# A change to a kernel

A Trainium2 kernel in raw Bass. Each change is traced through the code before it is run; then its result is given, and at the end why.

## The inputs

From the reference program:

~~~python
kernel_name = 'mk_flamingo_gated_d1_seqx_r4_42acc5'
~~~

The reference program's inputs, by name, type and shape:

~~~text
x: float32 [4, 512, 512]
ctx_1024: float32 [4, 512, 256]
g_xattn: float32 [1]
g_ffn: float32 [1]
L0_xattn_in_proj_w: float32 [512, 256]
L0_xattn_conv_w: float32 [512, 1, 4]
L0_xattn_conv_b: float32 [512]
L0_xattn_x_proj_w: float32 [48, 512]
L0_xattn_dt_proj_w: float32 [512, 16]
L0_xattn_dt_proj_b: float32 [512]
L0_xattn_A_log: float32 [512, 16]
L0_xattn_D: float32 [512]
L0_ffn_w_gate: float32 [2048, 512]
L0_ffn_w_up: float32 [2048, 512]
L0_ffn_w_down: float32 [512, 2048]
~~~

## The kernel

This version passes the check below.

~~~python
from contextlib import ExitStack
import concourse.bass as bass
from concourse import mybir
F32 = mybir.dt.float32
BF16 = mybir.dt.bfloat16
FP8 = mybir.dt.float8e4
ALU = mybir.AluOpType
ACT = mybir.ActivationFunctionType
AX = mybir.AxisListType.X
P = 128
BATCH, L, D = 4, 512, 512
DC = 256
NS = 16
RANK = 16
TAPS = 4
F = 2048
NT = D // P
UNITS = BATCH * NT
KC = DC // P
NPROJ = RANK + 2 * NS
GW = 256
FC = F // GW
FK = F // P
WCH = 2048
NW = D * F // P // WCH
LN_EPS, RMS_EPS, Q_EPS = 1e-5, 1e-6, 1e-5
MAGIC = 1.5 * 2.0 ** 23
CH = 2
NCH = NS // CH
NDB = 4
NPR = 4
DK = 3
VE, RR, NMR, M2, REC, XS, CS, CC, SS, MSQ, RH, F1, M3, REC2, FAC, OSC, MH = range(17)
LEAD = 32
class Chain:
    def __init__(self, eng, sem, base, lead=0, apart=None):
        self.eng, self.sem, self.at, self.apart = eng, sem, base + lead, apart
    def do(self, ins):
        ins.then_inc(self.sem, 1)
        self.at = self.at + 1
    def settle(self):
        self.eng.wait_ge(self.sem, self.at)
        if self.apart is not None and not isinstance(self.at, int):
            self.apart(self.eng)
    def step(self, ins):
        self.do(ins)
        self.settle()
def build(nc, x, ctxT, g_x, g_f, w_in, w_conv, b_conv, w_xp, w_dt, b_dt, a_log, d_skip, w_gate, w_up, w_down,
          b_rows, out):
    with ExitStack() as stack:
        def sb(name, shape, dt=F32):
            return stack.enter_context(nc.sbuf_tensor(name, shape, dt))
        def ps(name, shape, dt=F32):
            return stack.enter_context(nc.psum_tensor(name, shape, dt))
        def sem(name):
            return stack.enter_context(nc.semaphore(name))
        dt_all = sb("dt_all", [P, UNITS, L])
        x1 = dt_all[:, :, :].rearrange("p s (t c) -> p s t c", t=NT)
        u2_all = sb("u2_all", [P, UNITS, L])
        wq_gu = sb("wq_gu", [P, NT, FC, 2, GW], FP8)
        wq_dn = sb("wq_dn", [P, FK, D], FP8)
        ident = sb("ident", [P, P])
        ident_b = sb("ident_b", [P, P], BF16)
        ones = sb("ones", [P, P])
        neg_half = sb("neg_half", [P, UNITS])
        a_raw = sb("a_raw", [P, NT, NS])
        a_neg = sb("a_neg", [P, UNITS, NS])
        d_raw = sb("d_raw", [P, NT])
        d_half = sb("d_half", [P, UNITS])
        gates = sb("gates", [P, 2])
        tgate = sb("tgate", [P, 2])
        w_sum = sb("w_sum", [P, 3 * NW])
        w_mean = sb("w_mean", [P, 3])
        w_inv = sb("w_inv", [P, 3])
        k_gate = sb("k_gate", [P, 1])
        k_prod = sb("k_prod", [P, 1])
        k_out = sb("k_out", [P, 1])
        z_mv = sb("z_mv", [P, UNITS, 2])
        z_rstd = sb("z_rstd", [P, UNITS])
        z_nmr = sb("z_nmr", [P, UNITS])
        xdT = sb("xdT", [P, BATCH, NT, NPROJ])
        c_cur = sb("c_cur", [P, NT, NS])
        zn = sb("zn", [P, L])
        zt = sb("zt", [P, L])
        szT = sb("szT", [P, NT * P])
        st_x = sb("st_x", [P, UNITS, 6])
        w_xp_sb = sb("w_xp_sb", [P, NT, NPROJ])
        w_cv = sb("w_cv", [P, NT, TAPS])
        b_cv = sb("b_cv", [P, NT])
        b_bc = sb("b_bc", [P, NS, L])
        area_f = sb("area_f", [P, NW * WCH])
        area_s = sb("area_s", [P, 10752])
        def carve(area, at, cols, dt=F32):
            v = area[:, at:at + cols]
            return v if dt == F32 else v.bitcast(dt)
        h_buf = carve(area_f, 0, F)
        hq = carve(area_f, 2048, F // 2, BF16)
        hqT = carve(area_f, 3072, F // 2, BF16).rearrange("p (k t) -> p k t", t=P)
        t_buf = [carve(area_f, 4096 + GW * i, GW) for i in range(2)]
        xn = carve(area_f, 5120, D)
        xq = carve(area_f, 5632, D // 2, BF16)
        xqT = carve(area_f, 5888, D // 2, BF16).rearrange("p (k t) -> p k t", t=P)
        o_buf = [carve(area_f, 6144 + D * i, D) for i in range(2)]
        st6 = carve(area_f, 7168, 6)
        mv = carve(area_f, 7176, 2)
        sm = carve(area_f, 7184, 32)
        db = [carve(area_s, 1024 * i, 1024).rearrange("p (n l) -> p n l", n=CH) for i in range(NDB)]
        h_st = [carve(area_s, 4096 + L * i, L) for i in range(2)]
        p_st = [carve(area_s, 5120 + L * i, L) for i in range(NPR)]
        du = [carve(area_s, 7168 + L * i, L) for i in range(2)]
        du_skip = carve(area_s, 8192, L)
        xz = [carve(area_s, 8704 + L * i, L) for i in range(2)]
        xr = [carve(area_s, 9728 + L * i, L) for i in range(2)]
        stage = [b_bc[:, :, :].rearrange("p n l -> p (n l)"), area_f[:, :], area_f[:, :]]
        ctx_sb = carve(area_s, 0, 4096).rearrange("p (k b l) -> p k b l", k=KC, b=BATCH)
        xc = [carve(area_s, 4096 + L * i, L) for i in range(NT)]
        xb = [carve(area_s, 8704 + L * i, L) for i in range(NT)]
        th = [zn[:, :], zt[:, :], szT[:, :], carve(area_s, 7680, L)]
        w_in_sb = carve(area_s, 6144, 1024).rearrange("p (k e) -> p k e", k=KC)
        w_dt_sb = carve(area_s, 7168, 512)
        xd = carve(area_s, 7680, 512)
        dtl = carve(area_s, 8192, 512)
        l_buf = [carve(area_s, L * i, L) for i in range(NT)]
        d_buf = [carve(area_s, L * (NT + i), L) for i in range(NT)]
        pA = ps("pA", [P, 2, 512])
        pC = ps("pC", [P, 2, 512])
        pY = ps("pY", [P, 512])
        pG = [ps("pG0", [P, 512]), ps("pG1", [P, 512])]
        pT = ps("pT", [P, 512])
        pTb = pT[:, :].bitcast(BF16)
        px = [pA[:, 0, :], pA[:, 1, :], pC[:, 0, :], pC[:, 1, :]]
        pv = [pG[0][:, :], pG[1][:, :], pA[:, 0, :], pA[:, 1, :]]
        names = """tick c_small c_ctx c_x c_w c_bst c_g0 c_g1 c_g2
                   k_const k_acc k_tap k_conv k_th k_u k_px k_xdp k_xd k_tr k_xdT k_v k_av k_e k_ln k_d1 k_mx k_c k_dt
                   k_st k_zs k_a
                   k_abs k_ws k_wm k_p1 k_p2 k_p3
                   d_xz0 d_xz1 d_xr0 d_xr1 d_bbc0 d_bbc1 d_bbc2 d_bbc3 d_out0 d_out1
                   s_ccur s_exp s_dbu s_scan s_mul s_cb s_ytr s_du s_skip s_zn s_zt s_sz s_szp s_szT s_y s_x1
                   f_bn f_rr f_nm f_xn f_xs f_xm f_xq f_xqp f_xqT f_gu f_t f_a f_h f_sq f_mh f_rh f_hs f_hm f_hq
                   f_hqp f_hqT f_dn f_o""".split()
        S = {n: sem(n) for n in names}
        prime_by = {
            "sp": "c_bst d_out0 d_out1",
            "pe": "s_cb s_ytr s_szp k_tr",
            "gp": "s_dbu s_x1 s_sz k_conv",
            "act": "s_zn s_szT f_hqT k_xd k_xdT",
            "dve": "k_tap k_u k_mx k_dt s_scan s_mul s_y f_h f_o f_xq f_hq f_nm f_hs",
        }
        primed = " ".join(prime_by.values()).split()
        block = stack.enter_context(nc.Block())
        def alone(eng):
            eng.sem_inc(S["tick"], 1)
        def w(eng, name, value):
            if isinstance(value, int) and value <= 0:
                return
            eng.wait_ge(S[name], value + (LEAD if name in primed else 0))
            if not isinstance(value, int) and eng is nc.gpsimd:
                alone(eng)
        def prime(eng, text):
            for name in text.split():
                eng.sem_inc(S[name], LEAD)
        def chain(eng, name, base):
            return Chain(eng, S[name], base, LEAD if name in primed else 0)
        def inc(ins, name):
            ins.then_inc(S[name], 1)
        def phase1_done(eng):
            w(eng, "k_dt", UNITS)
            w(eng, "k_p3", NW)
        def ternary(m, c):
            return wq_gu[:, c, :, m, :] if m < 2 else wq_dn[:, NT * c:NT * c + NT, :]
        def as_ternary(m, v):
            return v.rearrange("p (c f) -> p c f", f=GW if m < 2 else D)
        def raw(m, c):
            return stage[m][:, c * WCH:(c + 1) * WCH] if isinstance(c, int) else stage[m][:, bass.ds(c * WCH, WCH)]
        abs_out = wq_dn[:, 0:2 * NT, :].rearrange("p k d -> p (k d)").bitcast(BF16)
        W_STEPS = {
            0: {0: [("sum", 1)], 1: [("mean", 1)], **{4 + 2 * c: [("p1", (1, c))] for c in range(NW)}},
            1: {2 * c: [("p3", (1, c))] for c in range(NW)},
            2: {**{1 + 2 * c: [("abs", (2, c))] for c in range(NW)}, 10: [("sum", 2)], 12: [("mean", 2)]},
            3: {**{2 * c: [("p1", (2, c))] for c in range(NW)}, **{8 + 2 * c: [("p3", (2, c))] for c in range(NW)}},
        }
        for s, c in [(0, c) for c in range(NW)]:
            W_STEPS[0].setdefault(6 + 2 * c, []).append(("p2", (1, c)))
            W_STEPS[3].setdefault(3 + 2 * c, []).append(("p2", (2, c)))
        def merged(s, slots, tables):
            steps = {}
            for t in tables:
                for n, fs in t.items():
                    steps.setdefault(n, []).extend(fs)
            if isinstance(s, int):
                for n, fs in W_STEPS.get(s, {}).items():
                    for name, arg in fs:
                        if name in slots:
                            steps.setdefault(n, []).append(lambda f=slots[name], a=arg: f(a))
            return steps
        @block.sync
        def _(sp):
            prime(sp, prime_by["sp"])
            for b in range(BATCH):
                sp.dma_start(ctx_sb[:, :, b, :], ctxT[b].rearrange("(k p) l -> p k l", p=P)).then_inc(S["c_ctx"], 16)
                if b == 0:
                    sp.dma_start(w_in_sb, w_in.rearrange("(k p) e -> p k e", p=P)).then_inc(S["c_small"], 16)
                    sp.dma_start(w_cv[:, :, :], w_conv).then_inc(S["c_small"], 16)
                    sp.dma_start(b_cv[:, :], b_conv).then_inc(S["c_small"], 16)
            sp.dma_start(stage[0].rearrange("p (k f) -> p k f", k=NT), w_gate.rearrange("(k p) f -> p k f", p=P)).then_inc(S["c_g0"], 16)
            one = lambda v: v.rearrange("(a n) -> a n", a=1)
            for dst, src in ((w_xp_sb[:, :, :], w_xp.rearrange("(t p) n -> p t n", p=P)), (w_dt_sb[0:RANK, :], w_dt),
                             (w_dt_sb[RANK:RANK + 1, :], one(b_dt)), (a_raw[:, :, :], a_log), (d_raw[:, :], d_skip),
                             (gates[:, 0:1], one(g_x).partition_broadcast(P)), (gates[:, 1:2], one(g_f).partition_broadcast(P))):
                sp.dma_start(dst, src).then_inc(S["c_w"], 16)
            sp.dma_start(dt_all[:, :, :], x.rearrange("b (t p) f -> p (b t) f", p=P)).then_inc(S["c_x"], 16)
            sp.dma_start(stage[1].rearrange("p (k f) -> p k f", k=NT), w_up.rearrange("(k p) f -> p k f", p=P)).then_inc(S["c_g1"], 16)
            with sp.Fori(0, BATCH) as b:
                w(sp, "k_xd", 2 * b + 2)
                sp.dma_start(b_rows[bass.ds(b, 1), :, :].rearrange("a n l -> (a n) l"), xd[RANK:RANK + NS, :]).then_inc(S["c_bst"], 16)
            phase1_done(sp)
            w(sp, "c_bst", 16 * BATCH)
            def at(t, b):
                return t[b] if isinstance(b, int) else t[bass.ds(b, 1)].rearrange("a l d -> (a l) d")
            def load_unit(r, k):
                s = NT * r + k
                w(sp, "s_zn", s - 1)
                w(sp, "s_x1", s - 1)
                xb, t, j = at(x, r), k % NT, k % 2
                sp.dma_start(xz[j], xb[t * P:(t + 1) * P, :]).then_inc(S[f"d_xz{j}"], 16)
                sp.dma_start(xr[j].rearrange("p (t c) -> p t c", t=NT),
                             xb[:, t * P:(t + 1) * P].rearrange("(t p) c -> p t c", p=P)).then_inc(S[f"d_xr{j}"], 16)
            def load_b(r):
                for q in range(4):
                    if not (isinstance(r, int) and r == 0):
                        w(sp, "s_dbu", (r * NT - 1) * NCH + 2 * q + 2)
                    sp.dma_start(b_bc[:, 4 * q:4 * q + 4, :], at(b_rows, r)[4 * q:4 * q + 4, :].partition_broadcast(P)).then_inc(S[f"d_bbc{q}"], 16)
            def store(r, k):
                t = NT * r + k
                if isinstance(t, int) and t < 0:
                    return
                while k < 0:
                    r, k = r - 1, k + NT
                w(sp, "f_o", t + 1)
                sp.dma_start(at(out, r)[k * P:(k + 1) * P, :], o_buf[k % 2]).then_inc(S[f"d_out{k % 2}"], 16)
            def span(r):
                for k in range(-1, NT - 1):
                    load_unit(r, k + 1)
                    if k == -1:
                        load_b(r)
                    store(r, k - 5)
            load_b(0)
            load_unit(0, 0)
            load_unit(0, 1)
            load_unit(0, 2)
            w(sp, "k_p3", 2 * NW)
            sp.dma_start(stage[2].rearrange("p (k d) -> p k d", k=FK), w_down.rearrange("(k p) d -> p k d", p=P)).then_inc(S["c_g2"], 16)
            load_unit(0, 3)
            span(1)
            with sp.Fori(2, BATCH) as r:
                span(r)
            for k in range(-2, NT):
                store(BATCH - 1, k)
            for j in range(2):
                w(sp, f"d_out{j}", 16 * UNITS // 2)
        @block.tensor
        def _(pe):
            prime(pe, prime_by["pe"])
            w(pe, "k_const", 6)
            w(pe, "c_small", 48)
            w(pe, "c_ctx", 16 * BATCH)
            with pe.Fori(0, BATCH) as b:
                for t in range(NT):
                    w(pe, "k_tap", 4 * (2 * b + t // 2) - 4)
                    for k in range(KC):
                        mm = pe.matmul(px[t], w_in_sb[:, k, t * P:(t + 1) * P],
                                       ctx_sb[:, k, bass.ds(b, 1), :].rearrange("p a l -> p (a l)"),
                                       start=(k == 0), stop=(k == KC - 1))
                    inc(mm, "k_px")
            def w_total(m):
                w(pe, "k_abs", NW * m + NW)
                bank = (pC[:, 0, :], pG[1][:, :], pG[0][:, :])[m]
                inc(pe.matmul(bank[:, 0:NW], ones[:, :], w_sum[:, NW * m:NW * m + NW], start=True, stop=True), "k_ws")
            w_total(0)
            w(pe, "c_w", 7 * 16)
            with pe.Fori(0, BATCH) as b:
                w(pe, "k_u", NT * b + NT)
                for k in range(NT):
                    mm = pe.matmul(pY[0:NPROJ, :], w_xp_sb[:, k, :], _row(u2_all, b * NT + k), start=(k == 0), stop=(k == NT - 1))
                inc(mm, "k_xdp")
                w(pe, "k_xd", 2 * b + 2)
                alone(pe)
                for k in range(NT):
                    mm = pe.transpose(pT[:, k * NPROJ:(k + 1) * NPROJ], xd[0:NPROJ, k * P:(k + 1) * P], ident[0:NPROJ, 0:NPROJ])
                inc(mm, "k_tr")
                for t in range(NT):
                    i = b * NT + t
                    w(pe, "k_mx", i - 3)
                    inc(pe.matmul(pv[t], w_dt_sb[0:RANK + 1, t * P:(t + 1) * P], dtl[0:RANK + 1, :],
                                  start=True, stop=True), "k_v")
            phase1_done(pe)
            def c_bcast(s, n):
                if n == 0:
                    w(pe, "s_ccur", s + 1)
                w(pe, "s_mul", s * NS + n - 1)
                for k in range(NT):
                    mm = pe.transpose(pC[:, n % 2, k * P:(k + 1) * P], c_cur[:, k, n:n + 1].to_broadcast([P, P]), ident[:, :])
                inc(mm, "s_cb")
            def y_sum(n, src):
                for k in range(NT):
                    mm = pe.matmul(pY[:, k * P:(k + 1) * P], src[:, k * P:(k + 1) * P], ident[:, :], is_transpose=True,
                                   start=(n == 0 and k == 0), stop=(n == NS and k == NT - 1), skip_group_check=True)
                inc(mm, "s_ytr")
            def z_transpose(s, done):
                w(pe, "s_sz", s + 1)
                w(pe, "f_o", done)
                for i, src in enumerate((zt, zn)):
                    for k in range(NT):
                        mm = pe.matmul(pT[:, k * P:(k + 1) * P], src[:, k * P:(k + 1) * P], ident[:, :], is_transpose=True,
                                       start=(i == 0 and k == 0), stop=(i == 1 and k == NT - 1), skip_group_check=True)
                inc(mm, "s_szp")
            def first_half(t, scans):
                def xq_tr():
                    w(pe, "f_xq", t + 1)
                    w(pe, "s_szT", scans)
                    w(pe, "f_o", t - 1)
                    for k in range(NT):
                        mm = pe.transpose(pTb[:, k * P:(k + 1) * P], xq[:, k * P:(k + 1) * P], ident_b[:, :])
                    inc(mm, "f_xqp")
                def gate_up(c):
                    if c == 0:
                        w(pe, "f_xqT", t + 1)
                    w(pe, "f_h", FC * t + c - 1)
                    alone(pe)
                    for k in range(NT):
                        mm = pe.matmul(pG[c % 2][:, :], xqT[:, k, :], wq_gu[:, k, c, :, :].rearrange("p m f -> p (m f)"),
                                       start=(k == 0), stop=(k == NT - 1))
                    inc(mm, "f_gu")
                steps = {6 + c: [lambda c=c: gate_up(c)] for c in range(FC)}
                steps[5] = [xq_tr]
                return steps
            def second_half(t, tiles):
                def hq_tr(half):
                    if half == 0:
                        w(pe, "f_hq", t + 1)
                        w(pe, "f_xqT", tiles)
                    else:
                        w(pe, "f_hqT", 2 * t + 1)
                    for k in range(FK // 2):
                        kk = half * (FK // 2) + k
                        mm = pe.transpose(pTb[:, k * P:(k + 1) * P], hq[:, kk * P:(kk + 1) * P], ident_b[:, :])
                    inc(mm, "f_hqp")
                def down(part):
                    if part == 0:
                        w(pe, "f_hqT", 2 * t + 2)
                        alone(pe)
                    for k in range(part * DK, min(part * DK + DK, FK)):
                        mm = pe.matmul(pT[:, :], hqT[:, k, :], wq_dn[:, k, :], start=(k == 0), stop=(k == FK - 1))
                    if part * DK + DK >= FK:
                        inc(mm, "f_dn")
                steps = {6: [lambda: hq_tr(0)], 7: [lambda: hq_tr(1)]}
                for part in range(-(-FK // DK)):
                    steps[8 + part] = [lambda part=part: down(part)]
                return steps
            def unit(s, j, t1, t2):
                tables = [{3: [lambda: z_transpose(s, 0 if t2 is None else t2)]}]
                if t1 is not None:
                    tables.append(first_half(t1, s + 1))
                if t2 is not None:
                    tables.append(second_half(t2, t2 + 2))
                steps = merged(s, {"sum": w_total}, tables)
                for n in range(NS + 1):
                    if n < NS:
                        c_bcast(s, n)
                    if n >= 1:
                        if n == 1:
                            w(pe, "s_y", s)
                        w(pe, "s_mul", s * NS + n)
                        y_sum(n - 1, p_st[(n - 1) % NPR])
                    for f in steps.get(n, []):
                        f()
                w(pe, "s_skip", s + 1)
                y_sum(NS, du_skip)
            _units(pe, unit)
            _flush(pe, lambda t: first_half(t, UNITS), lambda t, more: second_half(t, t + 2 if more else UNITS))
        @block.gpsimd
        def _(gp):
            prime(gp, prime_by["gp"])
            inc(gp.memset(ident[:, :], 0.0), "k_const")
            inc(gp.memset(ones[:, :], 1.0), "k_const")
            inc(gp.memset(neg_half[:, :], -0.5), "k_const")
            w(gp, "k_const", 3)
            inc(gp.affine_select(out=ident[:, :], in_=ident[:, :], compare_op=ALU.not_equal, fill=1.0, base=0,
                                 pattern=[[-1, P]], channel_multiplier=1), "k_const")
            w(gp, "k_const", 4)
            inc(gp.tensor_copy(ident_b[:, :], ident[:, :]), "k_const")
            inc(gp.memset(dtl[0:32, :], 1.0), "k_const")
            with gp.Fori(0, BATCH) as b:
                for t in range(NT):
                    w(gp, "k_tap", 4 * (2 * b + t // 2) + 3 + t % 2)
                    w(gp, "k_acc", 2 * (b * NT + t) + 2)
                    inc(gp.tensor_tensor(xc[t][:, 1:L], xc[t][:, 1:L], xb[t][:, 1:L], ALU.add), "k_conv")
            with gp.Fori(0, BATCH) as b:
                for t in range(NT):
                    i = b * NT + t
                    w(gp, "k_d1", i + 1)
                    inc(gp.tensor_tensor(d_buf[t], _row(dt_all, i), d_buf[t], ALU.subtract), "k_c")
            w(gp, "k_st", 2 * UNITS)
            zc = chain(gp, "k_zs", 0)
            zc.step(gp.tensor_scalar(z_rstd[:, :], z_mv[:, :, 1], LN_EPS, None, ALU.add))
            zc.step(gp.tensor_tensor(z_rstd[:, :], z_rstd[:, :], neg_half[:, :], ALU.pow))
            zc.step(gp.tensor_tensor(z_nmr[:, :], z_mv[:, :, 0], z_rstd[:, :], ALU.mult))
            zc.step(gp.tensor_scalar(z_nmr[:, :], z_nmr[:, :], -1.0, None, ALU.mult))
            phase1_done(gp)
            def residual(s, j):
                w(gp, "s_y", s + 1)
                w(gp, f"d_xr{j}", (s // 2) * 16 + 16)
                inc(gp.tensor_tensor(_row(dt_all, s), szT[:, :], xr[j], ALU.add), "s_x1")
            def z_gate(s):
                w(gp, "s_zt", s + 1)
                inc(gp.tensor_tensor(zt[:, :], zt[:, :], zn[:, :], ALU.mult), "s_sz")
            def x_rstd(t):
                w(gp, "f_bn", 3 * t + 3)
                w(gp, "f_xn", t)
                inc(gp.tensor_tensor(sm[:, RR:RR + 1], sm[:, VE:VE + 1], neg_half[:, 0:1], ALU.pow), "f_rr")
            def h_rstd(t):
                w(gp, "f_mh", 3 * t + 3)
                inc(gp.tensor_tensor(sm[:, RH:RH + 1], sm[:, MSQ:MSQ + 1], neg_half[:, 0:1], ALU.pow), "f_rh")
            def unit(s, j, t1, t2):
                w(gp, "s_dbu", s * NCH - NCH)
                inc(gp.tensor_tensor(du[j], _row(dt_all, s), _row(u2_all, s), ALU.mult), "s_du")
                w(gp, "s_du", s + 1)
                for c in range(NCH):
                    if c % 2 == 0:
                        w(gp, f"d_bbc{c // 2}", (s // NT) * 16 + 16)
                    w(gp, "s_scan", s * NS + CH * (c - NDB) + CH)
                    inc(gp.tensor_tensor(db[c % NDB], du[j].rearrange("p (a l) -> p a l", a=1).to_broadcast([P, CH, L]),
                                         b_bc[:, CH * c:CH * c + CH, :], ALU.mult), "s_dbu")
                    if c == 2 and not (isinstance(s, int) and s == 0):
                        residual(s - 1, 1 - j)
                    if c == 3:
                        if t1 is not None:
                            x_rstd(t1)
                        if t2 is not None:
                            h_rstd(t2)
                        z_gate(s)
            _units(gp, unit)
            residual(UNITS - 1, 1)
            _flush(gp, lambda t: {1: [lambda: x_rstd(t)]}, lambda t, more: {1: [lambda: h_rstd(t)]})
        @block.scalar
        def _(act):
            prime(act, prime_by["act"])
            def w_abs(m, c, chunk, dst):
                inc(act.activation(dst, chunk, ACT.Abs, accum_out=w_sum[:, NW * m + c:NW * m + c + 1] if isinstance(c, int)
                                   else w_sum[:, bass.ds(c + NW * m, 1)], saturate=False), "k_abs")
            def w_scale(m, chunk):
                inc(act.activation(chunk, chunk, ACT.Copy, scale=w_inv[:, m:m + 1], bias=MAGIC), "k_p1")
            w(act, "c_small", 48)
            def conv_starts(b, q):
                for t in (2 * q, 2 * q + 1):
                    i = b * NT + t
                    w(act, "k_px", i + 1)
                    w(act, "k_u", i - 3)
                    inc(act.activation(xc[t], px[t], ACT.Identity, scale=w_cv[:, t, TAPS - 1:TAPS], bias=b_cv[:, t:t + 1]), "k_acc")
                    inc(act.activation(xb[t][:, 1:L], px[t][:, 0:L - 1], ACT.Copy, scale=w_cv[:, t, TAPS - 2:TAPS - 1]), "k_acc")
            def silu_tanhs(b, q):
                for t in (2 * q, 2 * q + 1):
                    w(act, "k_conv", b * NT + t + 1)
                    inc(act.activation(th[t], xc[t], ACT.Tanh, scale=0.5), "k_th")
            def gate_sum(b):
                w(act, "k_abs", b)
                w_abs(0, b, raw(0, b), abs_out)
            _pairs(act, conv_starts, silu_tanhs)
            w(act, "c_g0", 16)
            for b in range(BATCH):
                gate_sum(b)
            w(act, "c_w", 7 * 16)
            inc(act.activation(a_raw[:, :, :], a_raw[:, :, :], ACT.Exp), "k_a")
            inc(act.activation(tgate[:, :], gates[:, :], ACT.Tanh), "k_a")
            w(act, "k_const", 6)
            w(act, "k_wm", 3)
            w(act, "c_g1", 16)
            with act.Fori(0, BATCH) as b:
                w(act, "k_xdp", b + 1)
                w(act, "c_bst", 16 * b)
                inc(act.activation(xd[0:NPROJ, :], pY[0:NPROJ, :], ACT.Copy, scale=0.5), "k_xd")
                inc(act.activation(dtl[0:RANK, :], pY[0:RANK, :], ACT.Copy, scale=0.5), "k_xd")
                w_scale(0, raw(0, b))
                w(act, "k_tr", b + 1)
                inc(act.activation(xdT[:, bass.ds(b, 1), :, :].rearrange("p a t n -> p (a t n)"), pT[:, 0:NT * NPROJ],
                                   ACT.Copy, scale=0.5), "k_xdT")
                w(act, "k_st", NT * b + NT)
                for t in range(NT):
                    i = b * NT + t
                    w(act, "k_v", i + 1)
                    alone(act)
                    inc(act.activation(_row(dt_all, i), pv[t], ACT.Abs), "k_av")
                for t in range(NT):
                    i = b * NT + t
                    w(act, "k_av", i + 1)
                    alone(act)
                    inc(act.activation(_row(dt_all, i), _row(dt_all, i), ACT.Exp, scale=-1.0), "k_e")
                for t in range(NT):
                    i = b * NT + t
                    w(act, "k_e", i + 1)
                    w(act, "k_dt", i - 3)
                    alone(act)
                    inc(act.activation(l_buf[t], _row(dt_all, i), ACT.Ln, bias=1.0), "k_ln")
                w(act, "k_abs", NW + b)
                w_abs(1, b, raw(1, b), abs_out)
            phase1_done(act)
            w(act, "k_xdT", BATCH)
            w(act, "k_a", 3)
            w(act, "k_zs", 4)
            def p1(mc):
                w(act, "k_wm", 3 * mc[0] + 3)
                w(act, "k_ws", mc[0] + 1)
                w_scale(mc[0], raw(*mc))
            def p3(mc):
                w(act, "k_p2", NW * mc[0] + mc[1] + 1)
                inc(act.activation(ternary(*mc), as_ternary(mc[0], raw(*mc)), ACT.Copy, bias=-MAGIC, saturate=False), "k_p3")
            def absolute(mc):
                w(act, "c_g2", 16)
                w(act, "k_abs", NW * mc[0] + mc[1])
                w_abs(mc[0], mc[1], raw(*mc), abs_out)
            def first_half(t):
                def norm():
                    w(act, "f_nm", t + 1)
                    w(act, "f_xq", t)
                    inc(act.activation(xn.rearrange("p (a c) -> p a c", a=NT), _tile(x1, t), ACT.Identity, scale=sm[:, RR:RR + 1],
                                       bias=sm[:, NMR:NMR + 1]), "f_xn")
                def scale_x():
                    w(act, "f_xs", 6 * t + 4)
                    inc(act.activation(xn, xn, ACT.Copy, scale=sm[:, XS:XS + 1], bias=MAGIC), "f_xm")
                def copy_xqT():
                    w(act, "f_xqp", t + 1)
                    inc(act.activation(xqT, pTb[:, 0:D].rearrange("p (k t) -> p k t", t=P), ACT.Copy), "f_xqT")
                def gate_tanh(c):
                    w(act, "f_gu", FC * t + c + 1)
                    w(act, "f_h", FC * t + c - 1)
                    inc(act.activation(t_buf[c % 2], pG[c % 2][:, 0:GW], ACT.Tanh, scale=sm[:, CS:CS + 1]), "f_t")
                steps = {6 + c: [lambda c=c: gate_tanh(c)] for c in range(FC)}
                steps.update({2: [norm], 3: [scale_x], 5: [copy_xqT]})
                return steps
            def second_half(t):
                def squares():
                    w(act, "f_h", FC * t + FC)
                    inc(act.activation(hq, h_buf, ACT.Square, accum_out=sm[:, SS:SS + 1]), "f_sq")
                def scale_h():
                    w(act, "f_hs", 5 * t + 4)
                    inc(act.activation(h_buf, h_buf, ACT.Copy, scale=sm[:, FAC:FAC + 1], bias=MAGIC), "f_hm")
                def copy_hqT(half):
                    w(act, "f_hqp", 2 * t + half + 1)
                    inc(act.activation(hqT[:, half * (FK // 2):(half + 1) * (FK // 2), :],
                                       pTb.rearrange("p (k t) -> p k t", t=P), ACT.Copy), "f_hqT")
                return {0: [squares], 2: [scale_h], 6: [lambda: copy_hqT(0)], 7: [lambda: copy_hqT(1)]}
            def unit(s, j, t1, t2):
                def exponential(n):
                    w(act, "s_scan", s * NS + n - 1)
                    inc(act.activation(pA[:, n % 2, :], _row(dt_all, s), ACT.Exp,
                                       scale=a_neg[:, bass.ds(s, 1), n:n + 1].rearrange("p a n -> p (a n)")), "s_exp")
                def z_norm():
                    w(act, f"d_xz{j}", (s // 2) * 16 + 16)
                    w(act, "s_szp", s)
                    inc(act.activation(zn[:, :], xz[j], ACT.Identity, scale=z_rstd[:, bass.ds(s, 1)],
                                       bias=z_nmr[:, bass.ds(s, 1)]), "s_zn")
                    w(act, "s_zn", s + 1)
                    inc(act.activation(zt[:, :], zn[:, :], ACT.Tanh, scale=0.5), "s_zt")
                def z_copy():
                    w(act, "s_szp", s + 1)
                    w(act, "s_x1", s)
                    inc(act.activation(szT[:, :], pT[:, :], ACT.Copy, scale=tgate[:, 0:1]), "s_szT")
                def skip():
                    w(act, "s_ytr", (NS + 1) * s)
                    inc(act.activation(du_skip, _row(u2_all, s), ACT.Copy, scale=d_half[:, bass.ds(s, 1)]), "s_skip")
                tables = [{0: [z_norm], 4: [z_copy], 14: [skip]}]
                if t1 is not None:
                    tables.append(first_half(t1))
                if t2 is not None:
                    tables.append(second_half(t2))
                steps = merged(s, {"p1": p1, "p3": p3, "abs": absolute}, tables)
                exponential(0)
                w(act, "s_cb", s * NS)
                inc(act.activation(c_cur[:, :, :], xdT[:, bass.ds(s // NT, 1), :, RANK + NS:NPROJ].rearrange("p a t n -> p (a t) n"),
                                   ACT.Copy), "s_ccur")
                for n in range(NS):
                    if n + 1 < NS:
                        exponential(n + 1)
                    for f in steps.get(n, []):
                        f()
            _units(act, unit)
            _flush(act, first_half, lambda t, more: second_half(t))
        @block.vector
        def _(dve):
            prime(dve, prime_by["dve"])
            w(dve, "c_small", 48)
            def taps(b, q):
                tc = chain(dve, "k_tap", 4 * (2 * b + q))
                for lag in (2, 3):
                    for t in (2 * q, 2 * q + 1):
                        if lag == 2:
                            w(dve, "k_acc", 2 * (b * NT + t) + 2)
                        else:
                            w(dve, "k_tap", 4 * (2 * b + q) + 1 + t % 2)
                        v = xb[t][:, lag:L]
                        tc.do(dve.scalar_tensor_tensor(out=v, in0=px[t][:, 0:L - lag], scalar=w_cv[:, t, TAPS - 1 - lag:TAPS - lag],
                                                       in1=v, op0=ALU.mult, op1=ALU.add))
            def silus(b, q):
                for t in (2 * q, 2 * q + 1):
                    i = b * NT + t
                    w(dve, "k_th", i + 1)
                    inc(dve.scalar_tensor_tensor(out=_row(u2_all, i), in0=th[t], scalar=1.0, in1=xc[t],
                                                 op0=ALU.add, op1=ALU.mult), "k_u")
            _pairs(dve, taps, silus)
            def w_means(m):
                mc = chain(dve, "k_wm", 3 * m)
                w(dve, "k_ws", m + 1)
                bank = (pC[:, 0, :], pG[1][:, :], pG[0][:, :])[m]
                mc.step(dve.tensor_reduce(w_mean[:, m:m + 1], bank[:, 0:NW], AX, ALU.add))
                mc.step(dve.tensor_scalar(w_mean[:, m:m + 1], w_mean[:, m:m + 1], 1.0 / (F * D), Q_EPS, ALU.mult, ALU.max))
                mc.step(dve.reciprocal(w_inv[:, m:m + 1], w_mean[:, m:m + 1]))
                if m == 1:
                    inc(dve.tensor_scalar(k_gate[:, :], w_mean[:, 0:1], 0.5 / 127.0, None, ALU.mult), "k_a")
                    inc(dve.tensor_scalar(k_prod[:, :], w_mean[:, 0:1], 0.5 / 127.0 ** 2, w_mean[:, 1:2], ALU.mult, ALU.mult), "k_a")
                if m == 2:
                    inc(dve.tensor_scalar(k_out[:, :], w_mean[:, 2:3], 1.0 / 127.0, tgate[:, 1:2], ALU.mult, ALU.mult), "k_a")
            def w_clip(chunk):
                inc(dve.tensor_scalar(chunk, chunk, MAGIC - 1.0, MAGIC + 1.0, ALU.max, ALU.min), "k_p2")
            w_means(0)
            w(dve, "k_a", 2)
            for b in range(BATCH):
                dve.tensor_scalar(a_neg[:, b * NT:(b + 1) * NT, :], a_raw[:, :, :], -1.0, None, ALU.mult)
                dve.tensor_scalar(d_half[:, b * NT:(b + 1) * NT], d_raw[:, :], 0.5, None, ALU.mult)
            inc(dve.tensor_scalar(tgate[:, 0:1], tgate[:, 0:1], 0.5, None, ALU.mult), "k_a")
            w(dve, "c_x", 16)
            with dve.Fori(0, BATCH) as b:
                for t in range(NT):
                    inc(dve.bn_stats(st_x[:, bass.ds(b * NT + t, 1), :].rearrange("p a v -> p (a v)"), _row(dt_all, b * NT + t)), "k_st")
                for t in range(NT):
                    i = b * NT + t
                    w(dve, "k_e", i + 1)
                    w(dve, "k_dt", i - 3)
                    inc(dve.tensor_scalar(d_buf[t], _row(dt_all, i), 1.0, -1.0, ALU.add, ALU.add), "k_d1")
                for t in range(NT):
                    i = b * NT + t
                    w(dve, "k_ln", i + 1)
                    inc(dve.scalar_tensor_tensor(out=l_buf[t], in0=pv[t], scalar=0.0, in1=l_buf[t],
                                                 op0=ALU.max, op1=ALU.add), "k_mx")
                for t in range(NT):
                    i = b * NT + t
                    w(dve, "k_mx", i + 1)
                    w(dve, "k_c", i + 1)
                    inc(dve.tensor_tensor(_row(dt_all, i), l_buf[t], d_buf[t], ALU.add), "k_dt")
                w(dve, "k_p1", b + 1)
                w_clip(raw(0, b))
            w(dve, "k_st", UNITS)
            for i in range(UNITS):
                inc(dve.bn_aggr(z_mv[:, i, :], st_x[:, i, :]), "k_st")
            w(dve, "k_p2", NW)
            dve.tensor_scalar(wq_gu[:, :, :, 0, :].rearrange("p k c f -> p (k c) f"), as_ternary(0, stage[0]), -MAGIC, None,
                              ALU.add, saturate=False).then_inc(S["k_p3"], NW)
            phase1_done(dve)
            w(dve, "k_a", 3)
            def p2(mc):
                w(dve, "k_p1", NW * mc[0] + mc[1] + 1)
                w_clip(raw(*mc))
            col = lambda i: sm[:, i:i + 1]
            def first_half(t):
                def stats():
                    bc = chain(dve, "f_bn", 3 * t)
                    w(dve, "s_x1", (t // NT) * NT + NT)
                    w(dve, "f_rr", t)
                    bc.step(dve.bn_stats(st6, _tile(x1, t)))
                    alone(dve)
                    bc.step(dve.bn_aggr(mv, st6))
                    bc.do(dve.tensor_scalar(col(VE), mv[:, 1:2], 1.0 + RMS_EPS, RMS_EPS * LN_EPS, ALU.mult, ALU.add))
                def nmr():
                    w(dve, "f_rr", t + 1)
                    inc(dve.tensor_scalar(col(NMR), mv[:, 0:1], -1.0, col(RR), ALU.mult, ALU.mult), "f_nm")
                def scales():
                    w(dve, "f_xn", t + 1)
                    xc_ = chain(dve, "f_xs", 6 * t)
                    xc_.step(dve.tensor_reduce(col(M2), xn, AX, ALU.max, apply_absolute_value=True))
                    xc_.step(dve.tensor_scalar(col(M2), col(M2), Q_EPS, None, ALU.max))
                    xc_.step(dve.reciprocal(col(REC), col(M2)))
                    xc_.step(dve.tensor_scalar(col(XS), col(REC), 127.0, None, ALU.mult))
                    xc_.step(dve.tensor_scalar(col(CS), col(M2), k_gate[:, :], None, ALU.mult))
                    xc_.step(dve.tensor_scalar(col(CC), col(M2), k_prod[:, :], col(M2), ALU.mult, ALU.mult))
                def x_round():
                    w(dve, "f_xm", t + 1)
                    inc(dve.tensor_scalar(xq, xn, -MAGIC, None, ALU.add), "f_xq")
                def products(c):
                    w(dve, "f_t", FC * t + c + 1)
                    tb, bank = t_buf[c % 2], pG[c % 2]
                    inc(dve.scalar_tensor_tensor(out=tb, in0=tb, scalar=1.0, in1=bank[:, 0:GW], op0=ALU.add, op1=ALU.mult), "f_a")
                    w(dve, "f_a", FC * t + c + 1)
                    inc(dve.tensor_tensor(h_buf[:, c * GW:(c + 1) * GW], tb, bank[:, GW:2 * GW], ALU.mult), "f_h")
                steps = {7 + c: [lambda c=c: products(c)] for c in range(FC)}
                steps.update({1: [stats], 2: [nmr], 3: [scales], 4: [x_round]})
                return steps
            def second_half(t, j):
                def h_max():
                    hc = chain(dve, "f_mh", 3 * t)
                    w(dve, "f_h", FC * t + FC)
                    hc.step(dve.tensor_reduce(col(MH), h_buf, AX, ALU.max, apply_absolute_value=True))
                def mean_sq():
                    hc = chain(dve, "f_mh", 3 * t + 1)
                    w(dve, "f_sq", t + 1)
                    hc.step(dve.tensor_scalar(col(MSQ), col(SS), col(CC), col(CC), ALU.mult, ALU.mult))
                    hc.do(dve.tensor_scalar(col(MSQ), col(MSQ), 1.0 / F, RMS_EPS, ALU.mult, ALU.add))
                def scales():
                    w(dve, "f_rh", t + 1)
                    hc = chain(dve, "f_hs", 5 * t)
                    hc.step(dve.tensor_scalar(col(F1), col(CC), col(RH), None, ALU.mult))
                    hc.step(dve.tensor_scalar(col(M3), col(MH), col(F1), Q_EPS, ALU.mult, ALU.max))
                    hc.step(dve.reciprocal(col(REC2), col(M3)))
                    hc.step(dve.tensor_scalar(col(FAC), col(REC2), 127.0, col(F1), ALU.mult, ALU.mult))
                    hc.step(dve.tensor_scalar(col(OSC), col(M3), k_out[:, :], None, ALU.mult))
                def h_round():
                    w(dve, "f_hm", t + 1)
                    inc(dve.tensor_scalar(hq, h_buf, -MAGIC, None, ALU.add), "f_hq")
                def output():
                    w(dve, "f_dn", t + 1)
                    w(dve, f"d_out{j}", (t // 2) * 16)
                    inc(dve.scalar_tensor_tensor(out=o_buf[j].rearrange("p (a c) -> p a c", a=NT),
                                                 in0=pT[:, :].rearrange("p (a c) -> p a c", a=NT), scalar=col(OSC),
                                                 in1=_tile(x1, t), op0=ALU.mult, op1=ALU.add), "f_o")
                return {0: [h_max], 1: [mean_sq], 2: [scales], 4: [h_round], 15: [output]}
            def unit(s, j, t1, t2):
                tables = []
                if t1 is not None:
                    tables.append(first_half(t1))
                if t2 is not None:
                    tables.append(second_half(t2, 1 - j))
                steps = merged(s, {"mean": w_means, "p2": p2}, tables)
                for n in range(NS + 1):
                    if n < NS:
                        w(dve, "s_exp", s * NS + n + 1)
                        w(dve, "s_dbu", s * NCH + n // CH + 1)
                        w(dve, "s_mul", s * NS + n - 1)
                        inc(dve.tensor_tensor_scan(h_st[n % 2], pA[:, n % 2, :], db[(n // CH) % NDB][:, n % CH, :], 0.0,
                                                   ALU.mult, ALU.add), "s_scan")
                    if n >= 1:
                        m = n - 1
                        w(dve, "s_scan", s * NS + m + 1)
                        w(dve, "s_cb", s * NS + m + 1)
                        w(dve, "s_ytr", (NS + 1) * s + m - NPR + (0 if m < NPR else 1))
                        inc(dve.tensor_tensor(p_st[m % NPR], h_st[m % 2], pC[:, m % 2, :], ALU.mult), "s_mul")
                    for f in steps.get(n, []):
                        f()
                w(dve, "s_ytr", (NS + 1) * (s + 1))
                w(dve, "s_szT", s + 1)
                inc(dve.tensor_tensor(szT[:, :], pY[:, :], szT[:, :], ALU.mult), "s_y")
            _units(dve, unit)
            _flush(dve, first_half, lambda t, more: second_half(t, t % 2 if isinstance(t, int) else parity[0]), parity)
def _row(t, s):
    return t[:, bass.ds(s, 1), :].rearrange("p a l -> p (a l)")
def _tile(x1, t):
    return x1[:, bass.ds((t // NT) * NT, NT), bass.ds(t % NT, 1), :].rearrange("p a t c -> p a (t c)")
parity = [0]
def _pairs(eng, early, late):
    def body(b, first):
        early(b, 0)
        if not first:
            late(b - 1, 1)
        early(b, 1)
        late(b, 0)
    body(0, True)
    with eng.Fori(1, BATCH) as b:
        body(b, False)
    late(BATCH - 1, 1)
def _units(eng, unit):
    for s in range(NT + 2):
        unit(s, s % 2, s - NT if s >= NT else None, s - NT - 1 if s > NT else None)
    with eng.Fori(NT // 2 + 1, UNITS // 2) as p:
        for j in range(2):
            s = 2 * p + j
            unit(s, j, s - NT, s - NT - 1)
def _flush(eng, first, second, parity=[0]):
    def run(*tables):
        for n in range(NS + 1):
            for t in tables:
                for f in t.get(n, []):
                    f()
    with eng.Fori(UNITS // 2 - 2, UNITS // 2) as p:
        for j in range(2):
            t = 2 * p + j
            parity[0] = 1 - j
            run(first(t), second(t - 1, True))
    run(second(UNITS - 1, False))
_OUT = (BATCH, L, D)
def kernel(**inputs):
    import numpy as np
    import concourse.bacc as bacc
    from concourse.bass_utils import run_bass_kernel_spmd
    pre = "L0_xattn_"
    a = {n: np.asarray(v) for n, v in inputs.items()}
    by_partition = lambda v: v.reshape((NT, P) + v.shape[1:]).swapaxes(0, 1)
    arrays = {
        "x": a["x"],
        "ctxT": a["ctx_1024"].transpose(0, 2, 1),
        "g_x": a["g_xattn"],
        "g_f": a["g_ffn"],
        "w_in": a[pre + "in_proj_w"].T,
        "w_conv": by_partition(a[pre + "conv_w"][:, 0, :]),
        "b_conv": by_partition(a[pre + "conv_b"]),
        "w_xp": a[pre + "x_proj_w"].T,
        "w_dt": a[pre + "dt_proj_w"].T,
        "b_dt": a[pre + "dt_proj_b"],
        "a_log": by_partition(a[pre + "A_log"]),
        "d_skip": by_partition(a[pre + "D"]),
        "w_gate": a["L0_ffn_w_gate"].T,
        "w_up": a["L0_ffn_w_up"].T,
        "w_down": a["L0_ffn_w_down"].T,
    }
    arrays = {n: np.ascontiguousarray(v) for n, v in arrays.items()}
    nc = bacc.Bacc("TRN2", target_bir_lowering=False, num_devices=1)
    aps = [nc.dram_tensor(n, v.shape, F32, kind="ExternalInput").ap() for n, v in arrays.items()]
    b_rows = nc.dram_tensor("b_rows", (BATCH, NS, L), F32, kind="Internal").ap()
    out = nc.dram_tensor("out", _OUT, F32, kind="ExternalOutput").ap()
    build(nc, *aps, b_rows, out)
    r = run_bass_kernel_spmd(nc, [arrays], core_ids=[0])
    return r.results[0]["out"]
~~~

## The check

Each version is built for the chip and then run in the instruction-level simulator with its race detector on. The run must end, and the outputs must be finite and agree with the reference within bounds. A version can fail by a data race, a semaphore race, a deadlock, NaN or inf, wrong values, a read of memory that it has not written, or a refusal by the build. The simulator fills memory that was never written with NaN and refuses most reads of bytes that still belong to an earlier tile. The race detector takes semaphore waits and drains, with what follows from them, as order. Queue order serves between TensorE's matmuls and transposes, except in the row-tile case below; on another engine it does not order a compute instruction's write after an earlier compute instruction's read, whatever the distance. It also counts as data races, when nothing orders them, two engines on one PSUM bank and 32-partition quadrant, reads included; two matmuls from different row tiles of one tiling mode into one bank and quadrant; and two Pool instructions in which different Q7 cores both read or both write the same 16 partitions, the cores being counted from each operand's start partition. A wait on an engine's compute instruction covers its earlier compute instructions. Most reads of SBUF or PSUM bytes last written under another tensor's name are refused, padding included.

## Change 1, to the kernel above

~~~diff
--- before.py
+++ after.py
@@ -130,7 +130,7 @@
         pTb = pT[:, :].bitcast(BF16)
         px = [pA[:, 0, :], pA[:, 1, :], pC[:, 0, :], pC[:, 1, :]]
         pv = [pG[0][:, :], pG[1][:, :], pA[:, 0, :], pA[:, 1, :]]
-        names = """tick c_small c_ctx c_x c_w c_bst c_g0 c_g1 c_g2
+        names = """tick c_small c_ctx0 c_ctx c_x c_w c_bst c_g0 c_g1 c_g2
                    k_const k_acc k_tap k_conv k_th k_u k_px k_xdp k_xd k_tr k_xdT k_v k_av k_e k_ln k_d1 k_mx k_c k_dt
                    k_st k_zs k_a
                    k_abs k_ws k_wm k_p1 k_p2 k_p3
@@ -197,7 +197,7 @@
         def _(sp):
             prime(sp, prime_by["sp"])
             for b in range(BATCH):
-                sp.dma_start(ctx_sb[:, :, b, :], ctxT[b].rearrange("(k p) l -> p k l", p=P)).then_inc(S["c_ctx"], 16)
+                sp.dma_start(ctx_sb[:, :, b, :], ctxT[b].rearrange("(k p) l -> p k l", p=P)).then_inc(S["c_ctx0" if b == 0 else "c_ctx"], 16)
                 if b == 0:
                     sp.dma_start(w_in_sb, w_in.rearrange("(k p) e -> p k e", p=P)).then_inc(S["c_small"], 16)
                     sp.dma_start(w_cv[:, :, :], w_conv).then_inc(S["c_small"], 16)
@@ -210,11 +210,9 @@
                 sp.dma_start(dst, src).then_inc(S["c_w"], 16)
             sp.dma_start(dt_all[:, :, :], x.rearrange("b (t p) f -> p (b t) f", p=P)).then_inc(S["c_x"], 16)
             sp.dma_start(stage[1].rearrange("p (k f) -> p k f", k=NT), w_up.rearrange("(k p) f -> p k f", p=P)).then_inc(S["c_g1"], 16)
-            with sp.Fori(0, BATCH) as b:
+            def store_b(b):
                 w(sp, "k_xd", 2 * b + 2)
-                sp.dma_start(b_rows[bass.ds(b, 1), :, :].rearrange("a n l -> (a n) l"), xd[RANK:RANK + NS, :]).then_inc(S["c_bst"], 16)
-            phase1_done(sp)
-            w(sp, "c_bst", 16 * BATCH)
+                sp.dma_start(at(b_rows, b), xd[RANK:RANK + NS, :]).then_inc(S["c_bst"], 16)
             def at(t, b):
                 return t[b] if isinstance(b, int) else t[bass.ds(b, 1)].rearrange("a l d -> (a l) d")
             def load_unit(r, k):
@@ -244,9 +242,16 @@
                     if k == -1:
                         load_b(r)
                     store(r, k - 5)
+            store_b(0)
+            w(sp, "c_bst", 16)
+            w(sp, "k_p3", NW)
             load_b(0)
+            w(sp, "k_u", UNITS)
             load_unit(0, 0)
             load_unit(0, 1)
+            with sp.Fori(1, BATCH) as b:
+                store_b(b)
+            w(sp, "c_bst", 16 * BATCH)
             load_unit(0, 2)
             w(sp, "k_p3", 2 * NW)
             sp.dma_start(stage[2].rearrange("p (k d) -> p k d", k=FK), w_down.rearrange("(k p) d -> p k d", p=P)).then_inc(S["c_g2"], 16)
@@ -263,15 +268,18 @@
             prime(pe, prime_by["pe"])
             w(pe, "k_const", 6)
             w(pe, "c_small", 48)
-            w(pe, "c_ctx", 16 * BATCH)
-            with pe.Fori(0, BATCH) as b:
+            w(pe, "c_ctx0", 16)
+            def project(b):
                 for t in range(NT):
                     w(pe, "k_tap", 4 * (2 * b + t // 2) - 4)
                     for k in range(KC):
-                        mm = pe.matmul(px[t], w_in_sb[:, k, t * P:(t + 1) * P],
-                                       ctx_sb[:, k, bass.ds(b, 1), :].rearrange("p a l -> p (a l)"),
+                        mm = pe.matmul(px[t], w_in_sb[:, k, t * P:(t + 1) * P], _row(ctx_sb[:, k, :, :], b),
                                        start=(k == 0), stop=(k == KC - 1))
                     inc(mm, "k_px")
+            project(0)
+            w(pe, "c_ctx", 16 * (BATCH - 1))
+            with pe.Fori(1, BATCH) as b:
+                project(b)
             def w_total(m):
                 w(pe, "k_abs", NW * m + NW)
                 bank = (pC[:, 0, :], pG[1][:, :], pG[0][:, :])[m]
@@ -474,13 +482,14 @@
             inc(act.activation(tgate[:, :], gates[:, :], ACT.Tanh), "k_a")
             w(act, "k_const", 6)
             w(act, "k_wm", 3)
+            for c in range(NW):
+                w_scale(0, raw(0, c))
             w(act, "c_g1", 16)
             with act.Fori(0, BATCH) as b:
                 w(act, "k_xdp", b + 1)
                 w(act, "c_bst", 16 * b)
                 inc(act.activation(xd[0:NPROJ, :], pY[0:NPROJ, :], ACT.Copy, scale=0.5), "k_xd")
                 inc(act.activation(dtl[0:RANK, :], pY[0:RANK, :], ACT.Copy, scale=0.5), "k_xd")
-                w_scale(0, raw(0, b))
                 w(act, "k_tr", b + 1)
                 inc(act.activation(xdT[:, bass.ds(b, 1), :, :].rearrange("p a t n -> p (a t n)"), pT[:, 0:NT * NPROJ],
                                    ACT.Copy, scale=0.5), "k_xdT")
@@ -627,6 +636,11 @@
                 dve.tensor_scalar(a_neg[:, b * NT:(b + 1) * NT, :], a_raw[:, :, :], -1.0, None, ALU.mult)
                 dve.tensor_scalar(d_half[:, b * NT:(b + 1) * NT], d_raw[:, :], 0.5, None, ALU.mult)
             inc(dve.tensor_scalar(tgate[:, 0:1], tgate[:, 0:1], 0.5, None, ALU.mult), "k_a")
+            for c in range(NW):
+                w(dve, "k_p1", c + 1)
+                w_clip(raw(0, c))
+                w(dve, "k_p2", c + 1)
+                inc(dve.tensor_scalar(ternary(0, c), as_ternary(0, raw(0, c)), -MAGIC, None, ALU.add, saturate=False), "k_p3")
             w(dve, "c_x", 16)
             with dve.Fori(0, BATCH) as b:
                 for t in range(NT):
@@ -646,14 +660,9 @@
                     w(dve, "k_mx", i + 1)
                     w(dve, "k_c", i + 1)
                     inc(dve.tensor_tensor(_row(dt_all, i), l_buf[t], d_buf[t], ALU.add), "k_dt")
-                w(dve, "k_p1", b + 1)
-                w_clip(raw(0, b))
             w(dve, "k_st", UNITS)
             for i in range(UNITS):
                 inc(dve.bn_aggr(z_mv[:, i, :], st_x[:, i, :]), "k_st")
-            w(dve, "k_p2", NW)
-            dve.tensor_scalar(wq_gu[:, :, :, 0, :].rearrange("p k c f -> p (k c) f"), as_ternary(0, stage[0]), -MAGIC, None,
-                              ALU.add, saturate=False).then_inc(S["k_p3"], NW)
             phase1_done(dve)
             w(dve, "k_a", 3)
             def p2(mc):
~~~

### Trace

1. The diff, hunk by hunk.
 - `names`: one new semaphore, `c_ctx0`, unprimed.
 - SP context loads: batch 0 counts on `c_ctx0`, batches 1 to 3 on `c_ctx`.
 - SP `b_rows` stores: the loop becomes `store_b(b)`. `phase1_done(sp)` and the wait for all of `c_bst` before `load_b(0)` go.
 - SP later: `store_b(0)`, `c_bst` 16, `k_p3` NW, `load_b(0)`, `k_u` UNITS, units 0 and 1, then `store_b(1..3)`, `c_bst` 64, `load_unit(0, 2)`.
 - PE: `project(0)` after `c_ctx0`, the rest after `c_ctx` 48; operand through `_row`.
 - ACT: the four `w_scale(0, ...)` move before the loop.
 - DVE: clip and rounding of matrix 0 move before the `c_x` wait, one chunk at a time, each raising `k_p3` by 1; the old clip and single big rounding go.

2. Context split. Does PE read unwritten context? `project(0)` reads `ctx_sb[:, k, 0, :]` after `c_ctx0` 16, one DMA, fully counted. Batches 1 to 3 follow `c_ctx` 48, three DMAs of 16, so only the full sum passes. `_row(ctx_sb[:, k, :, :], b)` picks the same `[P, L]` slice. For b=0 the `k_tap` values are -4 (t=0,1) and 0 (t=2,3), so `w` returns early. At b=1, t=0 the wait is 4, and at t=2 it is 8, as before. Closed.

3. `store_b` calls `at`, which is defined below it. The first call, `store_b(0)`, comes after `def at`, so the closure resolves. `at(b_rows, 0)` is `[NS, L]`, matching `xd[RANK:RANK + NS, :]`. Closed.

4. ACT scaling. `w_scale(0, raw(0, c))` writes chunks that `w_abs(0, ...)` read on the same engine. The wait `k_wm` 3 follows `k_ws` 1, which follows `k_abs` 4, so those reads are complete. `w_inv[:, 0]` is written by the third step of `k_wm`. Closed.

5. DVE rounding. For c=0: `k_p1` 1, clip raises `k_p2` to 1, wait `k_p2` 1, then round into `wq_gu[:, 0, :, 0, :]`, shape `[P, 8, 256]`; the source `[P, 2048]` viewed with f=256 gives `[P, 8, 256]`. For c=3 the counts are 4 and 4. NW is 512·2048/128/2048 = 4, so `k_p3` ends at 4, as the former `then_inc(S["k_p3"], NW)` gave. ACT raises `k_p3` only after `phase1_done(act)`, so no foreign increment meets the wait for NW. `abs_out` lies in `wq_dn`, apart from `wq_gu`. Closed.

6. Is there a cycle? ACT reaches the scalings after `c_w` and `k_wm` 3; DVE gives `k_wm` 3 in `w_means(0)` before waiting for `k_p1`. ACT loop b=0 waits for `c_bst` 0 plus LEAD, primed by SP. SP `store_b(0)` needs `k_xd` 2, from that trip. `k_p3` 4 needs only ACT scalings already past. `k_u` 16 belongs to the convolution, finished earlier. ACT b=1 waits for `c_bst` 16, already met by `store_b(0)`; b=2 needs `store_b(1)`, which SP reaches after issuing loads that do not block. No cycle.

7. Early `load_b(0)`. It overwrites `b_bc`, which is `stage[0]`. All reads of `stage[0]` end with the four roundings, covered by `k_p3` 4. It reads `b_rows[0]`, landed by `c_bst` 16; later stores write rows 1 to 3 of the DRAM tensor, disjoint. Closed.

8. Early `load_unit(0, 0)` and `(0, 1)`. They write `xz` at columns 8704 to 9728 and `xr` at 9728 to 10752 of `area_s`, the place of `xb[0..3]`. The last readers of `xb` are the Pool adds raising `k_conv`; ACT tanh waits on them, DVE silu waits on `k_th` and raises `k_u`. `k_u` 16 covers all of it. Later phase-1 buffers (`xd` 7680, `dtl` 8192 to 8704) stop below 8704. Closed.

9. The removed wait for all of `c_bst`. What did it protect besides `b_rows`? Each store reads `xd`, columns 7680 to 8192 of `area_s`, partitions 16 to 31. The carve `du = [carve(area_s, 7168 + L * i, L) ...]` puts `du[1]` at 7680 to 8192, on all 128 partitions. Pool writes it at the head of unit 1: `gp.tensor_tensor(du[j], _row(dt_all, s), ...)` with j=1.

10. Formerly unit 0 on Pool waited for `d_bbc0` 16, whose DMA was issued after SP had seen `c_bst` 64; hence `du[1]` followed every store's read. Now that DMA is issued after `c_bst` 16 only, before `store_b(1..3)`. What orders `store_b(3)` before `du[1]`?

11. Candidates:
 - ACT waits `c_bst` 16·b inside its loop: the last, b=3, asks for 48, which covers stores 0, 1 and 2. Nothing in ACT asks for 64.
 - `phase1_done(gp)` waits for `k_dt` 16 and `k_p3` 4, which carry ACT's 48 through `k_e` and `k_ln`, so stores 0 to 2 are ordered, not store 3.
 - Pool unit 0: `d_bbc0..3` (issued before the store), `s_scan`, `s_zt`. `s_zt` rests on `d_xz0` 16, from `load_unit(0, 0)`, also issued before.
 - Pool at unit 1 start: `w(gp, "s_dbu", 0)` returns at once.
 - `residual(0, 0)` comes at c=2 of unit 1, after the write, and needs `d_xr0` 16, again an early load.
 - SP's `w(sp, "c_bst", 16 * BATCH)` now precedes only `load_unit(0, 2)` and later DMAs, which unit 2 is the first to consume.
 So the completion of the fourth store reaches no wait ahead of Pool's write to `du[1]`.

12. The store is issued after `k_xd` 8, and its read of SBUF is asynchronous; the Trainium skill's DMA page gives the completion semaphore as the ordering that an author has. The real delay between them is long, so values would likely be right, but the detector counts waits, not time. Partitions 16 to 31, columns 7680 to 8192, are read by the DMA and written by Pool with no order.

13. Other reuse of moved-over bytes. `du[0]` at 7168 replaces `w_dt_sb`, last read by PE matmuls covered by `k_v` and `k_dt`. `du_skip` at 8192 replaces `dtl`, likewise. `p_st` ends at 7168. These close through `phase1_done`.

14. Weighing: the context split, gate weight path, bias load and early unit loads all close. One fault remains, the write-after-read between `store_b(3)` reading `xd` and unit 1's write of `du[1]`. It is missing an order on every schedule, so a data race is expected to be the first failure.

Verdict before the run: it fails with a data race (chance of passing: 6 in 100).

### Result

The version failed with a data race.

~~~text
RaceCondition: Single-core race (core 0)
WRITE(area_s) without proper synchronization with prior op READ(area_s) that updates c_bst to 96, but this WRITE only waited on c_bst >= 80. The prior op is SDMA packets on HWDGE queue of SP (qSPDynamicHW) engines 0,1,2,3,4,5,6,7,8,9,10,11,12,13,14,15 (#28 on engine 0).
Prior Instruction I-99 :  SP DMACopy out=[dt.float32@b_rows_set:R[SP_tmp_97][[512, 16], [1, 512]], R64[SP_bcreg1_lo:SP_bcreg1_hi]] in=[dt.float32@area_s_set+179712:[[10752, 16], [1, 512]], R64[SP_bcreg1_lo:SP_bcreg1_hi]] queue=qSPDynamicHW mode=Copy oob_is_err=True cce_op=AluOpType.bypass single_packet=False ant_dge_precooked=True  update:S[c_bst]+=16
Current Instruction I-2790 :  PL TensorTensor out=[dt.float32@area_s_set+7680:[[10752, 128], [1, 512]]] in=[dt.float32@dt_all_set+512:[[8192, 128], [1, 512]], dt.float32@u2_all_set+512:[[8192, 128], [1, 512]]] op=AluOpType.mult  update:S[s_du]++1
~~~

## Trying a fix

Steps 9 to 12 found this fault. The READ is `store_b(3)` of `xd`, whose `c_bst` 96 is 64 plus `LEAD`; the WRITE `area_s+7680` is unit 1's `du[1]`, covered only to 80, which is ACT's 48 plus `LEAD`. Pool needs the full count.

~~~diff
--- before.py
+++ after.py
@@ -416,4 +416,5 @@
             zc.step(gp.tensor_scalar(z_nmr[:, :], z_nmr[:, :], -1.0, None, ALU.mult))
             phase1_done(gp)
+            w(gp, "c_bst", 16 * BATCH)
             def residual(s, j):
                 w(gp, "s_y", s + 1)
~~~

Pool now waits for `c_bst` 96 before any write to `du`, so all four stores have finished reading `xd`. SP reaches `store_b(3)` without needing a Pool unit: it wants `k_xd`, `k_u` and `k_p3` only, and ACT's trips need only phase 1. So no cycle arises, and no count changes. The early loads stay early. The remaining risk is another race hidden behind this one; the other reused columns appear ordered. Chance of passing: 90 in 100.

The patched version passed the check.

The patched version passed, which confirms that the count was missing on Pool; it was not run on a chip. The patch cures the fault and keeps the whole change. Only unit 1's write of `du[1]` needs the wait, so unit 0's Pool work gives up its overlap with the last store. The forecast's "it wants `k_xd`, `k_u` and `k_p3` only" leaves out SP's own `w(sp, "c_bst", 16)`, which `store_b(0)` meets.

## Why change 1 failed

The deciding rule is the message's, and the Trainium skill's DMA page has it too: a DMA's completion semaphore shows a compute engine that the DMA has finished with its bytes only at that DMA's full count. Before the change SP's wait for `16 * BATCH` stood ahead of `load_b(0)`, and Pool's unit 0 waits on `d_bbc0`. A chip lacks the order too; a late store would put `du` values into `b_rows`. Unit 0's work makes that unlikely.

The trace in hindsight. The forecast was right, and by the real cause. Steps 9 to 11 decided it, and they hold. The result bears out step 11: no other wait brings the fourth store's completion to Pool ahead of the write. The clean points of steps 2 to 8 are supported by the patched version, which keeps those lines and passed. Step 12's remark that values would likely be right was not put to a run.

To carry over. When a wait on a DMA store's semaphore is moved behind later loads, check who next overwrites the store's SBUF source, and whether that writer's order came through those loads. Compare the semaphore's value once that store has completed in full, priming included, with the largest wait that reaches the writer.
